# A change to a kernel

A Trainium2 kernel in raw Bass. Each change is traced through the code before it is run; then its result is given, and at the end why.

## The inputs

The reference program's inputs, by name, type and shape:

~~~text
x: float32 [16, 100, 512]
ctx_2048: float32 [16, 361, 512]
mask_1xSxS2_ff0: float32 [1, 100, 361]
L0_attn_w_q: float32 [512, 512]
L0_attn_w_k: float32 [512, 512]
L0_attn_w_v: float32 [512, 512]
L0_attn_w_o: float32 [512, 512]
L0_xattn_Wq: float32 [512, 2048]
L0_xattn_bq: float32 [2048]
L0_xattn_Wk: float32 [512, 512]
L0_xattn_bk: float32 [512]
L0_xattn_Wv: float32 [512, 512]
L0_xattn_bv: float32 [512]
L0_xattn_Wo: float32 [2048, 512]
L0_xattn_qn_w: float32 [128]
L0_xattn_kn_w: float32 [128]
L0_ffn_router_w: float32 [512, 8]
L0_ffn_router_b: float32 [8]
L0_ffn_expert_w: float32 [8, 512, 512]
L0_ffn_expert_b: float32 [8, 512]
L0_ffn_proj_w: float32 [512, 512]
L0_ffn_proj_b: float32 [512]
L0_ffn_norm_w: float32 [512]
~~~

## The kernel

This version passes the check below. Parts that the changes do not touch are left out, as marked.

~~~python
from collections import namedtuple
from contextlib import ExitStack
import concourse.bass as bass
from concourse import mybir
F32 = mybir.dt.float32
F32R = mybir.dt.float32r
U32 = mybir.dt.uint32
BF16 = mybir.dt.bfloat16
I32 = mybir.dt.int32
ALU = mybir.AluOpType
ACT = mybir.ActivationFunctionType
AX = mybir.AxisListType
P = 128
B, S, D = 16, 100, 512
DC = D // P
BIG = 3.0e38
LN_EPS = 1e-5
RMS_EPS = 1e-6
SH, SHD = 16, 32
SR = P // SHD
# ... lines 21 to 26 stand in the diff
SE = 361
KC, KT = 3, 121
SEP = KC * KT
SEQ = SE + 1
E = 8
NT = 13
# ... lines 33 to 52 left out
def keep_busy(pe, out, ident, count):
    for _ in range(count):
        pe.matmul(out, lhsT=ident[:], rhs=ident[:], start=True, stop=True)
Head = namedtuple("Head", "bank bk_s bk_in Wkh Wkl Wvh Wvl ctxr ctxh ctxl pieces w_raw w_hi w_lo ctx_in ctx_hi ctx_lo k_done")
def cross_attention_head(nc, sem, bank, bk_s, stage, Wk, Wv):
    with ExitStack() as alias:
        def sb(name, shape, dt=F32R):
            return alias.enter_context(nc.sbuf_tensor(name, shape, dt))
# ... lines 61 to 63 left out
    pieces = [(w[:, c:c + 2], stage[:, c // 2], h[:, c:c + 2], l[:, c:c + 2])
              for w, h, l in ((Wk, Wkh, Wkl), (Wv, Wvh, Wvl)) for c in range(0, DC, 2)]
    return Head(bank, bk_s, sem("b_bk_in"), Wkh, Wkl, Wvh, Wvl, ctxr, ctxh, ctxl, pieces, [sem("b_w_raw0"), sem("b_w_raw1")], sem("b_w_hi"), sem("b_w_lo"),
                [sem("ctx_in0"), sem("ctx_in1")], sem("ctx_hi"), sem("ctx_lo"), sem("k_done"))
def first_key_bank(bank, c):
    return bank[(0, 1, 7)[c]]
def self_attention_phase(nc, sem, head, ctxT, bk, x_nat, xT, w_q, w_k, w_v, w_o, Wq, bq, qn_w, kn_w, causal, ident, ident_s, qwork, x1_d, q_d, rs_d):
    with ExitStack() as ctx:
        def sb(name, shape, dt=F32):
            return ctx.enter_context(nc.sbuf_tensor(name, shape, dt))
        wq_s = sb("a_wq", [P, DC, D])
        wk_s = sb("a_wk", [P, DC, D])
# ... lines 76 to 79 left out
        with nc.sbuf_tensor("a_stage", [P, 2, DC, D], F32) as stage:
            pass
        x1Th[1], x1Tl[1] = sb("a_x1Th1", [P, DC, GT], F32R), sb("a_x1Tl1", [P, DC, GT], F32R)
        qb = sb("a_qb", [P, 2, GB, XG, S])
# ... lines 84 to 93 left out
        with nc.sbuf_tensor("b_head_raw", [P, 2, 2, D], F32) as head_raw:
# ... lines 95 to 102 left out
        pT = sb("a_pT", [S, SR, DC, S])
# ... lines 104 to 110 left out
        bank = head.bank
        s_bank = bank[0:SR]
        consts, w_raw, w_hi, w_lo = sem("a_consts"), [sem("a_w_raw0"), sem("a_w_raw1")], sem("a_w_hi"), sem("a_w_lo")
        wq_in, wk_in = [[sem(f"a_{w}_in{m}") for m in range(DC)] for w in ("wq", "wk")]
# ... lines 115 to 117 left out
        qs_done, ks_done, qs_ev = sem("qs_done"), sem("ks_done"), sem("qs_ev")
        kn_ev, ks_ev = sem("kn_ev"), sem("ks_ev")
        sc_done, t_rdy, p_rdy = sem("sc_done"), sem("t_rdy"), sem("p_rdy")
        pt_done, pt_ev, v_done, v_ev = sem("pt_done"), sem("pt_ev"), sem("v_done"), sem("v_ev")
# ... lines 122 to 128 left out
        pieces = [(w_v, wvh[:], wvl[:]), (w_o, woh[:], wol[:])]
        pieces += [(Wq[n], Wqh[:, n], Wql[:, n]) for n in range(4)]
        NPAIR = B // 2
        NQ = B // GB * XH
        TAIL = HB * (B - GB) - 1
        def heads(i):
            return [m if m >= 0 else None for m in range(HB * (i - GB) - 1, HB * (i - GB) + HB - 1)]
        def q_bank(m):
            return bank[4 + m % 2]
        def ss_bank(u):
            return bank[6] if XG * u + XG < TAIL else bank[2 + u % 2]
        def p_bank(pair, is_q, half):
            return bank[4 + half] if pair else bank[half if is_q else 2 + half]
        block = ctx.enter_context(nc.Block())
        @block.sync
        def _(sp):
            def store_four(u):
                group, kv = u // XKV, u % XKV
                sp.wait_ge(q_ev, XG * u + XG)
                for b in range(GB):
                    sp.dma_start(q_d[(GB * group + b) * XKV + kv], qb[:, u % 2, b].rearrange("p h t -> p (h t)")).then_inc(q_out[u % 2], 16)
                sp.wait_ge(qrs_set, u + 1)
                for r in range(XG):
                    dst = rs_d[GB * group:GB * (group + 1), kv, r, :].unsqueeze(0)
                    sp.dma_start(dst, qrs[r * SHD:r * SHD + 1, :].rearrange("p (b t) -> p b t", b=GB)).then_inc(rs_out, 16)
# ... lines 154 to 159 left out
            for dst, src, loaded in ((wk_s, w_k, wk_in), (wq_s, w_q, wq_in)):
                for m in range(DC):
                    sp.dma_start(dst[:, :, m * P:(m + 1) * P], src[:, :, m * P:(m + 1) * P]).then_inc(loaded[m], 16)
            sp.dma_start(qkw_s[:, 0:1], qn_w).then_inc(consts, 16)
            sp.dma_start(qkw_s[:, 1:2], kn_w).then_inc(consts, 16)
            sp.dma_start(ident_s[:], ident).then_inc(consts, 16)
            sp.dma_start(stage[:, 0], pieces[0][0]).then_inc(w_raw[0], 16)
            sp.dma_start(xs[:], x_nat[0]).then_inc(x_in, 16)
            sp.dma_start(stage[:, 1], pieces[1][0]).then_inc(w_raw[1], 16)
            sp.dma_start(bq_s[:], bq).then_inc(bq_in, 16)
            for i in range(B):
                if i % 2 == 0 and i // 2 + 1 < NPAIR:
                    sp.wait_ge(xT_lo, i // 2 + 1)
                    if i == 0:
                        sp.wait_ge(qs_done, 2)
                    sp.dma_start(xTr[:], xT[i // 2 + 1]).then_inc(xT_in, 16)
                if i >= 1:
                    sp.wait_ge(x1_rdy, i)
                    sp.dma_start(x1_d[i - 1], x1_s[:]).then_inc(x1_out, 16)
                    sp.wait_ge(ysum, i)
                    sp.dma_start(xs[:], x_nat[i]).then_inc(x_in, 16)
                if i == 0:
                    for n in range(2, len(pieces)):
                        sp.wait_ge(w_lo, n - 1)
                        sp.dma_start(stage[:, n % 2], pieces[n][0]).then_inc(w_raw[n % 2], 16)
                store_heads(heads(i))
            sp.dma_start(head.bk_s[:], bk.partition_broadcast(KT)).then_inc(head.bk_in, 16)
            sp.wait_ge(v_done, B)
            for n in range(2):
                sp.dma_start(head_raw[:, n], head.pieces[n][0]).then_inc(head.w_raw[n], 16)
            sp.wait_ge(x1_rdy, B)
            sp.dma_start(x1_d[B - 1], x1_s[:]).then_inc(x1_out, 16)
            sp.wait_ge(oT_done, B)
            sp.wait_ge(qx_done, XH * (B // GB - 1))
            for n in range(2):
                sp.dma_start(head.ctxr[:, n], ctxT[n]).then_inc(head.ctx_in[n], 16)
            for m in range(TAIL, NQ):
                if m % XG == XG - 1:
                    store_four(m // XG)
                for n in range(2):
                    if m == KV_FRAME[n] + 3:
                        sp.wait_ge(head.w_lo, n + 1)
                        sp.dma_start(head_raw[:, n], head.pieces[2 + n][0]).then_inc(head.w_raw[n], 16)
# ... lines 203 to 207 left out
            for slot in q_out:
                sp.wait_ge(slot, 16 * GB * NQ // XG // 2)
        @block.tensor
        def _(pe):
            def project(pair, w, ms, loaded):
                is_q = w is wq_s
                pe.wait_ge(xT_in, 16 * (pair + 1))
                for m in ms:
                    if pair and m % 2 == 0:
                        wait(pe, sq_set, HB * (2 * pair - 2 + is_q - GB) - 1 + m // 2)
                    if pair == 0:
                        pe.wait_ge(loaded[m], 16)
                    for c in range(DC):
                        mm = pe.matmul(p_bank(pair, is_q, m // 2)[:, m % 2 * 2 * S:(m % 2 + 1) * 2 * S],
                                       lhsT=w[:, c, m * P:(m + 1) * P], rhs=xTr[:, c, :], start=c == 0, stop=c == DC - 1)
                    if m % 2:
                        mm.then_inc(qs_done if is_q else ks_done, 1)
            def query_head(m):
                group, kv, cols = m // XH, m // XG % XKV, slice(m % XG * XHD, (m % XG + 1) * XHD)
                if m % XH == 0:
                    pe.wait_ge(x1T_lo, GB * (group + 1))
                if group == 0 and m % XG == 0:
                    pe.wait_ge(w_lo, 3 + kv)
                if m >= 2:
                    pe.wait_ge(sq_set, m - 1)
                product3(pe, q_bank(m)[:, 0:GT], lambda c: Wqh[:, kv, c, cols], lambda c: Wql[:, kv, c, cols],
                         lambda c: x1Th[group % 2][:, c, :], lambda c: x1Tl[group % 2][:, c, :], range(DC)).then_inc(qx_done, 1)
            def square_sums(u):
# ... lines 236 to 238 left out
                if ss_bank(u) is not bank[6]:
# ... lines 240 to 244 left out
            def transpose_x1(b):
                pe.wait_ge(x1_rdy, b + 1)
                for c in range(DC):
                    mm = pe.transpose(bank[6][:, c * S:(c + 1) * S], x1_s[:, c * P:(c + 1) * P], ident_s[0:S, 0:S])
                mm.then_inc(x1T_done, 1)
            def context_keys(c):
                pe.wait_ge(head.ctx_lo, c + 1)
# ... lines 252 to 279 stand in the diff
                product3(pe, bank[7][0:S, :], lambda c: xTh[:, c, cols], lambda c: xTl[:, c, cols],
                         lambda c: wvh[:, c, :], lambda c: wvl[:, c, :], range(2), last=False)
                if i > GB:
                    transpose_x1(i - 1)
                product3(pe, bank[7][0:S, :], lambda c: xTh[:, c, cols], lambda c: xTl[:, c, cols],
                         lambda c: wvh[:, c, :], lambda c: wvl[:, c, :], range(2, DC), first=False).then_inc(v_done, 1)
                if 1 <= i <= GB:
                    transpose_x1(i - 1)
                if pair + 1 < NPAIR:
                    project(pair + 1, (wk_s, wq_s)[par], range(DC), (wk_in, wq_in)[par])
# ... lines 290 to 297 stand in the diff
                    mm.then_inc(pt_done, 1)
                if m[2] is not None:
                    if pair + 1 < NPAIR:
                        pe.wait_ge((kn_ev, qs_ev)[par], 2 * (pair + 1) + 1)
                        query_head(m[1])
                        pe.wait_ge((kn_ev, qs_ev)[par], 2 * (pair + 1) + 2)
                    query_head(m[2])
                pe.wait_ge(v_ev, i + 1)
                pe.wait_ge(pt_ev, 4 * i + SR)
                for c in range(DC):
                    for r in range(SR):
                        h = SR * c + r
# ... lines 310 to 315 stand in the diff
                    square_sums(m[0] // XG)
                if m[3] is not None:
                    query_head(m[3])
                if m[0] is not None:
                    pe.wait_ge(ln_set, m[0] // XG + 1)
                pe.wait_ge(oT_lo, i + 1)
                if i == 0:
                    pe.wait_ge(w_lo, 2)
                product3(pe, bank[6][0:S, :], lambda c: oTh[:, c, :], lambda c: oTl[:, c, :],
# ... lines 325 to 327 left out
            keep_busy(pe, bank[3][:, 0:P], ident_s, 8)
            transpose_x1(B - 1)
            keep_busy(pe, bank[3][:, 0:P], ident_s, 8)
# ... lines 331 to 339 left out
        def _(act):
            def split_hi(n):
                act.wait_ge(w_raw[n % 2], 16 * (n // 2 + 1))
                act.activation(pieces[n][1], stage[:, n % 2], ACT.Copy).then_inc(w_hi, 1)
            def context_weights_hi(n):
                act.wait_ge(head.w_raw[n % 2], 16 * (n // 2 + 1))
                act.activation(head.pieces[n][2], head_raw[:, n % 2], ACT.Copy).then_inc(head.w_hi, 1)
            def scaled_q(pair, half):
                act.wait_ge(qs_done, 2 * pair + half + 1)
                act.activation(qTs[:, 2 * half:2 * half + 2].rearrange("p c t -> p (c t)"), p_bank(pair, True, half)[:, 0:4 * S], ACT.Copy,
                               scale=float(SHD) ** -0.5).then_inc(qs_ev, 1)
# ... lines 351 to 360 left out
            def probs_T(i, r):
                act.wait_ge(pt_done, 4 * i + r + 1)
                act.activation(pT[:, r].rearrange("k c t -> k (c t)"), s_bank[r][0:S, 0:DC * S], ACT.Copy).then_inc(pt_ev, 1)
            def rows_hi(b):
                par = b // GB % 2
                act.wait_ge(x1T_done, b + 1)
                if b == GB:
                    act.wait_ge(w_lo, len(pieces))
                if b % GB == 0 and b >= 2 * GB:
                    act.wait_ge(qx_done, XH * (b // GB - 1))
                act.activation(x1Th[par][:, :, b % GB * S:(b % GB + 1) * S],
                               bank[6][:, 0:DC * S].rearrange("p (c t) -> p c t", c=DC), ACT.Copy).then_inc(x1T_hi, 1)
# ... lines 373 to 379 left out
            def roots(u):
                act.wait_ge(ss_done, u + 1)
                wait(act, rs_out, 16 * XG * u)
                act.activation(qrs[:], ss_bank(u)[:, 0:GT], ACT.Ln, bias=rms_eps_s[:, 0:1]).then_inc(ln_set, 1)
                act.wait_ge(ln_set, u + 1)
# ... lines 385 to 394 stand in the diff
                pair, par = i // 2, i % 2
# ... lines 396 to 436 stand in the diff
            rows_hi(B - 1)
            for m in range(t + 1, NQ):
                head_squares(m)
                if m % XG == 0:
                    roots(m // XG - 1)
# ... lines 442 to 445 left out
        def _(dve):
            def split_lo(n):
                dve.wait_ge(w_hi, n + 1)
                dve.tensor_tensor(pieces[n][2], stage[:, n % 2], pieces[n][1].bitcast(F32),
                                  ALU.subtract).then_inc(w_lo, 1)
            def context_weights_lo(n):
                dve.wait_ge(head.w_hi, n + 1)
                dve.tensor_tensor(head.pieces[n][3], head_raw[:, n % 2], head.pieces[n][2].bitcast(F32),
                                  ALU.subtract).then_inc(head.w_lo, 1)
            def copy_k(pair, half):
                dve.wait_ge(ks_done, 2 * pair + half + 1)
                dve.tensor_copy(kTn[:, 2 * half:2 * half + 2].rearrange("p c t -> p (c t)"),
                                p_bank(pair, False, half)[:, 0:4 * S]).then_inc(kn_ev, 1)
# ... lines 459 to 461 left out
            def masked(i, r):
                dve.wait_ge(sc_done, 4 * i + r + 1)
                dve.memset(carry[:, r:r + 1], 0.0)
                for c in range(DC):
                    h = r * DC + c
                    t = dve.tensor_tensor_reduce(out=probs[:, r, c, :], in0=s_bank[r][0:S, c * S:(c + 1) * S],
                                                 in1=causal_s[:], scale=-1.0, scalar=BIG, op0=ALU.add,
                                                 op1=ALU.min, accum_out=nmax[:, h:h + 1])
                t.then_inc(t_rdy, 1)
# ... lines 471 to 476 stand in the diff
                dve.wait_ge(y_done, b + 1)
                dve.tensor_tensor(x1_s[:], bank[6][0:S, :], xs[:], ALU.add).then_inc(ysum, 1)
            def statistics(b):
                dve.wait_ge(ysum, b + 1)
                dve.bn_stats(stat[:], x1_s[:]).then_inc(stat_set, 1)
                dve.wait_ge(stat_set, b + 1)
                dve.memset(carry[:, SR:SR + 1], 0.0)
                dve.bn_aggr(mv[:], stat[:]).then_inc(mv_set, 1)
            def apply_norm(b):
                dve.wait_ge(rstd_set, 2 * (b + 1))
                dve.tensor_scalar(x1_s[:], x1_s[:], mv[:, 0:1], rstd[:, 0:1], ALU.subtract, ALU.mult).then_inc(x1_rdy, 1)
            def rows_lo(b):
                par, cols = b // GB % 2, slice(b % GB * S, (b % GB + 1) * S)
                dve.wait_ge(x1T_hi, b + 1)
                dve.tensor_tensor(x1Tl[par][:, :, cols], bank[6][:, 0:DC * S].rearrange("p (c t) -> p c t", c=DC),
                                  x1Th[par][:, :, cols].bitcast(F32), ALU.subtract).then_inc(x1T_lo, 1)
            def queries(m):
                if m is None:
                    return
                u = m // XG
                dve.wait_ge(qx_done, m + 1)
                if m == 0:
                    dve.wait_ge(w_lo, len(pieces))
                if m % XG == 0:
                    wait(dve, q_out[u % 2], 16 * GB * (u // 2))
                dve.tensor_scalar(qb[:, u % 2, :, m % XG, :], q_bank(m)[:, 0:GT].rearrange("p (b t) -> p b t", b=GB),
                                  bq_s[:, m % XH:m % XH + 1], qkw_s[:, 3:4], ALU.add, ALU.mult).then_inc(q_ev, 1)
# ... lines 504 to 510 left out
            dve.wait_ge(consts, 48)
            dve.tensor_tensor(qkw_s[:, 2:3], qkw_s[:, 0:1], qkw_s[:, 1:2], ALU.mult).then_inc(qkw_set, 1)
            dve.wait_ge(qkw_set, 1)
            dve.tensor_scalar(qkw_s[:, 3:4], qkw_s[:, 2:3], float(XHD) ** 0.5, None, ALU.mult).then_inc(qkw_set, 1)
            dve.memset(ones_s[:], 1.0).then_inc(ones_set, 1)
            split_lo(0)
            split_lo(1)
            dve.wait_ge(bq_in, 16)
            dve.wait_ge(qkw_set, 2)
# ... lines 520 to 552 stand in the diff
                dve.tensor_tensor(oTl[:].rearrange("p c t -> p (c t)"), bank[7][:, 0:DC * S],
                                  oTh[:].bitcast(F32).rearrange("p c t -> p (c t)"), ALU.subtract).then_inc(oT_lo, 1)
                if pair + 1 < NPAIR:
                    if par == 0:
                        if i < GB:
                            dve.wait_ge(ks_ev, pair + 1)
                            copy_k(pair + 1, 0)
# ... lines 560 to 567 stand in the diff
            statistics(B - 1)
            apply_norm(B - 1)
            queries(t)
            rows_lo(B - 1)
            for m in range(t + 1, NQ):
                queries(m)
# ... lines 574 to 576 left out
        def _(pool):
            def keys_in_place(pair):
                pool.wait_ge(kn_ev, 2 * (pair + 1))
                pool.tensor_tensor(pcarry[:], half_s[:, 0:1], half_s[:, 0:1], ALU.add)
                pool.tensor_scalar(kTs[:].rearrange("p c t -> p (c t)"), kTn[:].rearrange("p c t -> p (c t)"), 1.0, 1.0,
                                   ALU.mult, ALU.mult).then_inc(ks_ev, 1)
# ... lines 583 to 592 left out
            def row_root(b):
                pool.wait_ge(mv_set, b + 1)
                pool.tensor_tensor(rstd[:], mv[:, 1:2], ln_eps_s[0:S, :], ALU.add).then_inc(rstd_set, 1)
                pool.wait_ge(rstd_set, 2 * b + 1)
                pool.tensor_tensor(rstd[:], rstd[:], half_s[0:S, 0:1], ALU.pow).then_inc(rstd_set, 1)
            pool.wait_ge(half_set, 3)
# ... lines 599 to 607 stand in the diff
                if par == 1 and pair + 1 < NPAIR:
                    pool.wait_ge(sc_done, 4 * i + 4)
                    keys_in_place(pair + 1)
            t = TAIL
            row_root(B - 1)
            for m in range(t + 1, NQ):
                if m - 1 in CTX_FRAME:
                    split_context(CTX_FRAME.index(m - 1))
def cross_attention_phase(nc, sem, head, stage, ctxT, Wo, bv, mask, ident_s, router_w, router_b, route_c, expert_w, Ehl, x1_d, q_d, rs_d, x2_d):
    with ExitStack() as ctx:
        def sb(name, shape, dt=F32):
            return ctx.enter_context(nc.sbuf_tensor(name, shape, dt))
# ... lines 620 to 636 left out
        with nc.sbuf_tensor("b_q_raw", [P, 2, 2, XG * S], F32) as q_raw:
# ... lines 638 to 640 left out
        with nc.sbuf_tensor("b_equal", [S, (B - 1) * E * E], F32) as equal_s:
            pass
        kTh = sb("b_kTh", [P, 2, XKV, SEP + 1], F32R)
        with nc.sbuf_tensor("b_above", [S, (B - 1) * E * E], F32) as above_s:
# ... lines 645 to 653 left out
        bank = head.bank
        s_bank, t_bank, o_bank, kv_bank, y_bank = bank[0:2], bank[2:4], bank[4], bank[5:7], bank[7]
        bk_in, consts, set_up = head.bk_in, sem("b_consts"), sem("b_set_up")
        w_raw, w_hi, w_lo = head.w_raw, head.w_hi, head.w_lo
# ... lines 658 to 661 left out
        pt_done, pt_hi, pt_lo = sem("b_pt_done"), sem("b_pt_hi"), sem("b_pt_lo")
# ... lines 663 to 670 left out
        tri_s = route_const(stage, 3)
        e_raw, e_hi, e_lo = [sem(f"b_e_raw{n}") for n in range(2 * PRE)], sem("b_e_hi"), sem("b_e_lo")
        rw_s = stage[:, 0, 0, 0:DC * E].rearrange("p (c e) -> p c e", e=E)
        rb_s = stage[0:S, 0, 0, DC * E:(DC + 1) * E]
        x2T = stage[:, 0, 1, 0:DC * S]
        logits_s, rank_s, cst = router_logits(stage), router_ranks(stage), route_consts(stage)
        KV_PIECES = len(head.pieces)
        pieces = [(piece[0], piece[2], piece[3]) for piece in head.pieces]
        pieces += [(Wo[:, c:c + 2], Woh[:, c:c + 2], Wol[:, c:c + 2]) for c in range(0, XH, 2)]
# ... lines 680 to 693 left out
        def key_bank(jn, c):
            return first_key_bank(bank, c) if isinstance(jn, int) and jn == 0 else kv_bank[KEY_BANK[c]]
# ... lines 696 to 701 left out
        def _(sp):
# ... lines 703 to 713 left out
            def load_weights(n):
                if n >= 2:
                    sp.wait_ge(w_lo, n - 1)
                sp.dma_start(stage[:, n % 2], pieces[n][0]).then_inc(w_raw[n % 2], 16)
            load_q(0, 0, 0)
            sp.dma_start(bv_s[:], bv).then_inc(consts, 16)
            sp.dma_start(mask_s[:], mask).then_inc(consts, 16)
            def body(j, par):
# ... lines 722 to 752 left out
                if first:
                    load_weights(KV_PIECES + 6)
                    load_weights(KV_PIECES + 7)
                    sp.wait_ge(w_lo, len(pieces))
# ... lines 757 to 761 left out
        def _(pe):
            def scores(j, s, h, par):
                if h == 0:
                    pe.wait_ge(q_lo, 4 * j + s + 1)
                    if s == 0:
                        pe.wait_ge(kt_lo, 3 * (j + 1))
                wait(pe, t_rdy, 16 * j + 4 * s + h - 1)
                q = [q_s[:, s % 2, k, h * S:(h + 1) * S] for k in range(2)]
                k_ = [kTh[:, par, s, 0:SEQ], kTl[:, par, s, 0:SEQ]]
                product3(pe, s_bank[h % 2][0:S, 0:SEQ], lambda c: q[0], lambda c: q[1],
                         lambda c: k_[0], lambda c: k_[1], range(1)).then_inc(s_done, 1)
            def transpose_probs(n, s, c):
# ... lines 774 to 778 left out
                for h in range(XG):
                    mm = pe.transpose(t_bank[c % 2][0:KT, h * S:(h + 1) * S],
                                      probs[:, s % 2, h, c * KT:(c + 1) * KT], ident_s[0:S, 0:S])
                mm.then_inc(pt_done, 1)
            def values_product(n, kv, j):
# ... lines 784 to 787 left out
                cols = slice(kv * XHD, (kv + 1) * XHD)
                product3(pe, o_bank[:, 0:XG * S], lambda c: Vh[:, c, cols], lambda c: Vl[:, c, cols],
# ... lines 790 to 795 left out
            def keys(jn, c, chunks=range(DC)):
                if chunks[0] == 0:
# ... lines 798 to 800 left out
                    elif not (isinstance(jn, int) and jn == 0):
# ... lines 802 to 807 left out
            def transpose_keys(jn, c):
                if c == 1:
                    pe.wait_ge(kt_lo, 3 * jn + 1)
                    if isinstance(jn, int) and jn == 1:
                        keep_busy(pe, kv_bank[KEY_T_BANK[c]][:, 0:P], ident_s, 7)
                pe.wait_ge(k_rdy, 3 * jn + c + 1)
                for kv in range(XKV):
                    mm = pe.transpose(kv_bank[KEY_T_BANK[c]][:, kv * KT:(kv + 1) * KT],
                                      kn[:, c % 2, kv * XHD:(kv + 1) * XHD], ident_s[0:KT, 0:KT])
                mm.then_inc(kt_done, 1)
            def output(j, kv, heads=range(XG)):
                if heads[0] == 0:
                    pe.wait_ge(o_lo, 4 * j + kv + 1)
                if kv == 0 and heads[0] == 0:
                    wait(pe, ysum, j)
                mm = product3(pe, y_bank[0:S, :], lambda h: oTh[:, kv, h * S:(h + 1) * S],
                              lambda h: oTl[:, kv, h * S:(h + 1) * S], lambda h: Woh[:, XG * kv + h, :],
                              lambda h: Wol[:, XG * kv + h, :], heads, first=kv == 0 and heads[0] == 0,
                              last=kv == XKV - 1 and heads[-1] == XG - 1)
                if kv == XKV - 1 and heads[-1] == XG - 1:
                    mm.then_inc(y_done, 1)
            def transpose_x2(b):
                pe.wait_ge(x2_rdy, b + 1)
                for c in range(DC):
                    mm = pe.transpose(kv_bank[0][:, c * S:(c + 1) * S], y_s[:, c * P:(c + 1) * P], ident_s[0:S, 0:S])
# ... lines 833 to 841 left out
            pe.wait_ge(w_lo, KV_PIECES)
# ... lines 843 to 848 left out
            def body(j, par):
                first, last, past = kinds(j)
                for s in range(1 if past else 4):
# ... lines 852 to 860 left out
                    for h in range(3):
                        if now:
                            scores(j, s, h, par)
                        if first and s == 1 and h == 0:
                            keep_busy(pe, kv_bank[0][:, 0:P], ident_s, 16)
# ... lines 866 to 872 left out
                    if now:
                        scores(j, s, 3, par)
# ... lines 875 to 881 left out
                    if s >= 2 and first:
                        pe.wait_ge(w_lo, KV_PIECES + 2 * (s - 1))
# ... lines 884 to 907 left out
                elif first:
                    pe.wait_ge(w_lo, len(pieces))
            over_batches(pe, body)
        @block.scalar
        def _(act):
            def split_hi(n):
                act.wait_ge(w_raw[n % 2], 16 * (n // 2 + 1))
                act.activation(pieces[n][1], stage[:, n % 2], ACT.Copy).then_inc(w_hi, 1)
            def keys_hi(jn, c, par):
                act.wait_ge(kt_done, 3 * jn + c + 1)
                act.activation(kTh[:, par, :, c * KT:(c + 1) * KT],
# ... lines 919 to 923 left out
            def probs_hi(n, c):
                act.wait_ge(pt_done, 3 * n + c + 1)
# ... lines 926 to 935 left out
            def x2_transposed(b):
                act.wait_ge(rt_done, b + 1)
                wait(act, lg_done, b)
                if isinstance(b, int) and b == 0:
                    act.wait_ge(w_lo, len(pieces))
# ... lines 941 to 951 left out
            act.wait_ge(consts, 32)
            def body(j, par):
                first, last, past = kinds(j)
                for s in range(1 if past else 4):
# ... lines 956 to 966 left out
                    if first:
                        for k in range(2):
                            split_hi(KV_PIECES + 2 * s + k)
# ... lines 970 to 980 left out
                    if s in (2, 3) and not last:
                        keys_hi(j + 1, s - 2, 1 - par)
                    if s == 3 and not last:
                        keys_hi(j + 1, 2, 1 - par)
# ... lines 985 to 988 left out
        def _(dve):
            def split_lo(n):
                dve.wait_ge(w_hi, n + 1)
                dve.tensor_tensor(pieces[n][2], stage[:, n % 2], pieces[n][1].bitcast(F32),
                                  ALU.subtract).then_inc(w_lo, 1)
# ... lines 994 to 1011 left out
            def keys_lo(jn, c, par):
                dve.wait_ge(kt_hi, 3 * jn + c + 1)
                cols = slice(c * KT, (c + 1) * KT)
                dve.tensor_tensor(kTl[:, par, :, cols],
                                  kv_bank[KEY_T_BANK[c]][:, 0:XKV * KT].rearrange("d (k t) -> d k t", k=XKV),
                                  kTh[:, par, :, cols].bitcast(F32), ALU.subtract).then_inc(kt_lo, 1)
# ... lines 1018 to 1025 left out
            def masked(j, s, h):
                dve.wait_ge(s_done, 16 * j + 4 * s + h + 1)
                dve.memset(carry[:, h:h + 1], 0.0)
                dve.tensor_tensor_reduce(out=probs[:, s % 2, h, 0:SE], in0=s_bank[h % 2][0:S, 0:SE], in1=mask_s[:],
                                         scale=-1.0, scalar=BIG, op0=ALU.add, op1=ALU.min,
                                         accum_out=nmax[:, s % 2, h:h + 1]).then_inc(t_rdy, 1)
            def invert_sums(j, s, h):
                dve.wait_ge(e_rdy, 16 * j + 4 * s + h + 2)
                dve.reciprocal(rinv[:, s % 2, h:h + 2], psums[:, s % 2, h:h + 2]).then_inc(ri_set, 1)
            def queries(n):
                if n < 4 * B:
                    dve.wait_ge(q_in[n % 2], 32 * (n // 2 + 1))
                    dve.tensor_tensor(q_raw[:, n % 2, 1], q_raw[:, n % 2, 1], q_raw[:, n % 2, 0], ALU.mult).then_inc(q_rdy, 1)
# ... lines 1039 to 1042 left out
            queries(0)
# ... lines 1044 to 1056 left out
            dve.wait_ge(consts, 32)
            def body(j, par):
                first, last, past = kinds(j)
                for s in range(1 if past else 4):
                    n, before, now = 4 * j + s, not (first and s == 0), not past
                    for h in range(3):
# ... lines 1063 to 1066 left out
                        if s == 3 and h == 0 and not last:
                            keys_lo(j + 1, 0, 1 - par)
# ... lines 1069 to 1072 left out
                    if now:
                        queries(n + 1)
                        masked(j, s, 3)
                        invert_sums(j, s, 0)
                        if s in (2, 3) and not last:
                            key_norm(j + 1, s - 2)
                        invert_sums(j, s, 2)
                    if first:
                        for k in range(2):
                            split_lo(KV_PIECES + 2 * s + k)
# ... lines 1083 to 1088 left out
                    if s == 3 and not first:
                        apply_norm(j - 1)
# ... lines 1091 to 1101 left out
                    if s == 3 and not last:
                        keys_lo(j + 1, 1, 1 - par)
                        keys_lo(j + 1, 2, 1 - par)
                    if s == 3 and not first:
                        dve.wait_ge(x2_out, 16 * j)
                if past:
# ... lines 1108 to 1111 left out
                    apply_norm(j - 1)
# ... lines 1113 to 1151 left out
            def apply_norm(j):
                dve.wait_ge(rstd_set, 2 * (j + 1))
                dve.tensor_scalar(y_s[:], y_s[:], mv[:, 0:1], rstd[:, 0:1], ALU.subtract,
                                  ALU.mult).then_inc(x2_rdy, 1)
            over_batches(dve, body)
        @block.gpsimd
        def _(pool):
# ... lines 1159 to 1192 left out
            def body(j, par):
# ... lines 1194 to 1227 left out
def expert_alias(nc, expert_w, split, count, phase):
    pieces = []
    with ExitStack() as raw:
        low = []
        for e in range(count):
            raw.enter_context(nc.sbuf_tensor(f"{phase}_Eskip{e}", [P, DC, D], F32))
            low.append(raw.enter_context(nc.sbuf_tensor(f"{phase}_Eraw{e}", [P, DC, D], F32)))
    return [split_piece(expert_w[e], low[e], split[:, e], k) for e in range(count) for k in range(2)]
def split_piece(src, raw, hl, k):
    half = slice(2 * k, 2 * k + 2)
    return [src[:, half]] + [a[:, half].rearrange("p c d -> p (c d)") for a in (raw, hl[:, 0], hl[:, 1])]
def router_logits(stage):
    return stage[0:S, 1, 1, D - B * E:D].rearrange("p (b e) -> p b e", e=E)
def router_ranks(stage):
    return stage[0:S, 1, 0, P:P + B * E].rearrange("p (b e) -> p b e", e=E)
def route_consts(stage):
    return stage[:, 1, 1, 0:ROUTE_COLS]
def route_const(stage, k):
    return route_consts(stage)[0:S, ROUTE_SPANS[k][0]:ROUTE_SPANS[k][1]]
def feed_forward_phase(nc, sem, bank, stage, rank_set, x2_out, x2_d, y_d, pick_d, expert_w, Ehl, expert_b, proj_w, proj_b, norm_w,
                       ident_s, out):
    x2_f = x2_d.rearrange("b s d -> (b s) d")
    out_f = out.rearrange("b s d -> (b s) d")
    with ExitStack() as ctx:
        def sb(name, shape, dt=F32):
            return ctx.enter_context(nc.sbuf_tensor(name, shape, dt))
        with ExitStack() as tail:
            def tl(name, shape, dt=F32):
                return tail.enter_context(nc.sbuf_tensor(name, shape, dt))
# ... lines 1257 to 1261 left out
        pieces = expert_alias(nc, expert_w, Ehl, E, "c")
        sb("c_Eall", [P, E, 2, DC, D])
        below_s, iota_s, slot_s, tri_s, thr_s, tokid_s = [route_const(stage, k) for k in range(len(ROUTE_SPANS))]
# ... lines 1265 to 1268 left out
        nw_s, pb_s, ones_s = stage[:, 0, 0], stage[0:2 * BR, 0, 1], stage[:, 1, 0, 0:P]
# ... lines 1270 to 1274 left out
        logit, rank = router_logits(stage), router_ranks(stage)
        with ExitStack() as early:
            def rt(name, shape):
                return early.enter_context(nc.sbuf_tensor(name, shape, F32))
# ... lines 1279 to 1288 left out
        with nc.sbuf_tensor("c_cmp", [S, 2 * B, NT - 1], F32) as cmp_s, nc.sbuf_tensor("c_te_cmp", [1, NJ, E], F32) as te_cmp, \
                nc.sbuf_tensor("c_ntile", [S, E, NT], F32) as ntile:
            pass
        xgh, xgl = sb("c_xgh", [P, 2, DC, P], F32R), sb("c_xgl", [P, 2, DC, P], F32R)
        with nc.sbuf_tensor("c_Z", [S, 2 * B, 2, NJ], BF16) as Zs, nc.sbuf_tensor("c_by_pick", [S, 3, 2, B, E], F32) as by_pick:
            pass
        h_s, y_s = sb("c_h", [P, 2, D]), sb("c_y", [P, 2, D])
        with nc.sbuf_tensor("c_Q", [S, 2 * B, P], BF16) as Qs, nc.sbuf_tensor("c_Zone", [S, 2 * B, NJ], BF16) as Zone:
            pass
        with nc.sbuf_tensor("c_Pskip", [P, DC, D], F32), nc.sbuf_tensor("c_Praw", [P, DC, D], F32) as Praw:
            pass
        Phl = sb("c_Phl", [P, 2, DC, D], F32R)
        t_bank, h_bank, p_bank = bank[0:2], bank[2:4], bank[2:4]
        in_bank, all_bank, tok_bank = bank[5:8]
        x2_in, eb_in = [sem(f"c_x2_in{k}") for k in range(5)], sem("c_eb_in")
        set_up, pick_out, pick_in = sem("c_set_up"), sem("c_pick_out"), sem("c_pick_in")
        w_raw, w_hi, w_lo = [sem(f"c_w_raw{k}") for k in range(18)], sem("c_w_hi"), [sem("c_w_lo_pool"), sem("c_w_lo_dve")]
# ... lines 1306 to 1316 left out
        pieces += [split_piece(proj_w, Praw, Phl, k) for k in range(2)]
        NP = len(pieces)
# ... lines 1319 to 1326 left out
        def _(sp):
            def load_piece(n):
                raw = pieces[n][1].rearrange("p (c d) -> p c d", c=2)
                sp.dma_start(raw, pieces[n][0]).then_inc(w_raw[n], 16)
# ... lines 1331 to 1367 left out
        def _(pe):
# ... lines 1369 to 1380 left out
            def transpose_slots(j):
                pe.wait_ge(xg_in[j % (2 * NG)], 16 * (j // (2 * NG) + 1))
                for c in range(DC):
                    mm = pe.transpose(t_bank[j % 2][:, c * P:(c + 1) * P], xg[:, j % (2 * NG), c * P:(c + 1) * P], ident_s[:])
# ... lines 1385 to 1389 left out
            for j in range(NJ):
# ... lines 1391 to 1395 left out
                if PRE <= j < E:
                    pe.wait_ge(w_lo[0], j - PRE + 1)
                    pe.wait_ge(w_lo[1], j - PRE + 1)
# ... lines 1399 to 1406 left out
            def transpose_combined(t):
                pe.wait_ge(c_rdy, t + 1)
                n = rows(t)
                for c in range(DC):
                    mm = pe.transpose(t_bank[t % 2][:, c * P:c * P + n], r_s[0:n, 0, t, c * P:(c + 1) * P], ident_s[0:n, 0:n])
                mm.then_inc(ct_done, 1)
            keep_busy(pe, t_bank[0][:, 0:P], ident_s, 44)
            pe.wait_ge(h_rdy, NJ)
            pe.wait_ge(pb_split, 3)
            pe.wait_ge(w_lo[0], E - PRE + 2)
            transpose_combined(0)
            for t in range(NT):
                if 2 <= t and t + 1 < NT:
                    transpose_combined(t + 1)
                if t == 0:
                    keep_busy(pe, p_bank[0][:, 0:P], ident_s, 5)
# ... lines 1423 to 1433 left out
        def _(act):
            def split_hi(n):
                act.wait_ge(w_raw[n], 16)
                act.activation(pieces[n][2], pieces[n][1], ACT.Copy).then_inc(w_hi, 1)
# ... lines 1438 to 1440 left out
            for n in range(2 * PRE, 2 * LATE):
                split_hi(n)
# ... lines 1443 to 1447 left out
            for j in range(NJ):
                if j + 1 < NJ:
                    slots_hi(j + 1)
                if 1 <= j <= 4:
                    split_hi(2 * LATE + j - 1)
# ... lines 1453 to 1455 left out
                if j == E + 4:
                    split_hi(2 * E)
                    split_hi(2 * E + 1)
# ... lines 1459 to 1499 left out
        def _(dve):
# ... lines 1501 to 1570 left out
            def split_lo(n):
                dve.wait_ge(w_hi, n + 1 - 2 * PRE)
                dve.tensor_tensor(pieces[n][3], pieces[n][1], pieces[n][2].bitcast(F32), ALU.subtract).then_inc(w_lo[1], 1)
# ... lines 1574 to 1577 left out
            split_lo(2 * PRE + 1)
# ... lines 1579 to 1596 left out
            split_lo(2 * PRE + 3)
            slots_lo(0)
            dve.wait_ge(eb_in, 16)
            for j in range(NJ):
                if j == 0:
                    split_lo(2 * PRE + 5)
                if j + 1 < NJ:
                    slots_lo(j + 1)
                if j in (3, 5):
                    split_lo(2 * LATE + j - 2)
# ... lines 1607 to 1621 left out
            def residual(t):
                n = rows(t)
                dve.wait_ge(p_done, t + 1)
                if t % 3 == 0:
                    dve.wait_ge(x2_in[t // 3], 16)
                dve.tensor_tensor(u_s[0:n, t], p_bank[t % 2][0:n, :], x2_tile(t), ALU.add).then_inc(u_rdy, 1)
# ... lines 1628 to 1656 left out
            for t in range(NT + 4):
# ... lines 1658 to 1665 left out
                if 1 <= t <= NT:
                    residual(t - 1)
# ... lines 1668 to 1674 left out
        def _(pool):
            def split_lo(n):
                pool.wait_ge(w_hi, n + 1 - 2 * PRE)
                pool.tensor_tensor(pieces[n][3], pieces[n][1], pieces[n][2].bitcast(F32), ALU.subtract).then_inc(w_lo[0], 1)
# ... lines 1679 to 1727 left out
def build(nc, args, out):
# ... lines 1729 to 1738 left out
    with ExitStack() as ctx:
        def sem(name):
            return ctx.enter_context(nc.semaphore(name))
        a = args
        with nc.sbuf_tensor("a_qsq", [P, SQ, GT], F32) as qsq, nc.sbuf_tensor("a_ones", [P, SHD], F32) as ones_s:
            pass
        stage = ctx.enter_context(nc.sbuf_tensor("stage", [P, 2, 2, D], F32))
        ident_s = ctx.enter_context(nc.sbuf_tensor("ident", [P, P], F32))
        bk_s = ctx.enter_context(nc.sbuf_tensor("bk", [KT, XKV * XHD], F32))
        with nc.sbuf_tensor("Esplit", [P, E, 2, DC, D], F32R) as Ehl:
            pass
        bank = [ctx.enter_context(nc.psum_tensor(f"bank{k}", [P, 512], F32)) for k in range(8)]
        head = cross_attention_head(nc, sem, bank, bk_s, stage, a["Wk"], a["Wv"])
# ... lines 1752 to 1755 left out
        rank_set, x2_out = cross_attention_phase(nc, sem, head, stage, a["ctxT"], a["Wo"], a["bv"],
# ... lines 1757 to 1759 left out
        feed_forward_phase(nc, sem, bank, stage, rank_set, x2_out, x2_d, y_d, pick_d, a["expert_w"], Ehl, a["expert_b"], a["proj_w"],
# ... lines 1761 to 1818 left out
~~~

## The check

Each version is built for the chip and then run in the instruction-level simulator with its race detector on. The run must end, and the outputs must be finite and agree with the reference within bounds. A version can fail by a data race, a semaphore race, a deadlock, NaN or inf, wrong values, a read of memory that it has not written, or a refusal by the build. The simulator fills memory that was never written with NaN and refuses most reads of bytes that still belong to an earlier tile.

## Change 1, to the kernel above

~~~diff
--- before.py
+++ after.py
@@ -21,6 +21,7 @@
 GB, HB = 4, 4
 GT = GB * S
 SQ = 5
+WQ_SPLITS = ((), (2,), (3, 4), (5,))
 KV_FRAME, CTX_FRAME = (50, 52, 59, 61), (48, 50, 57)
 XH, XKV, XHD = 16, 4, 128
 XG = XH // XKV
@@ -252,28 +253,32 @@
                 pe.wait_ge(head.w_lo, 2)
                 product3(pe, first_key_bank(bank, c)[0:KT, :], lambda i: head.ctxh[:, c, i, :], lambda i: head.ctxl[:, c, i, :],
                          lambda i: head.Wkh[:, i, :], lambda i: head.Wkl[:, i, :], range(DC)).then_inc(head.k_done, 1)
-            project(0, wk_s, range(DC), wk_in)
-            project(0, wq_s, range(DC), wq_in)
-            pe.wait_ge(consts, 48)
-            for i in range(B):
-                pair, par = i // 2, i % 2
-                m = heads(i)
-                pe.wait_ge(qs_ev, 2 * (pair + 1))
-                pe.wait_ge(ks_ev, pair + 1)
-                if par == 1 and pair + 1 < NPAIR:
-                    pe.wait_ge(kn_ev, 2 * (pair + 2))
-                cols = slice(par * S, (par + 1) * S)
+            def scores(i):
+                pe.wait_ge(qs_ev, 2 * (i // 2 + 1))
+                pe.wait_ge(ks_ev, i // 2 + 1)
+                cols = slice(i % 2 * S, (i % 2 + 1) * S)
                 for c in range(DC):
                     for r in range(SR):
                         mm = pe.matmul(s_bank[r][0:S, c * S:(c + 1) * S], lhsT=qTs[r * SHD:(r + 1) * SHD, c, cols],
                                        rhs=kTs[r * SHD:(r + 1) * SHD, c, cols], start=True, stop=True)
                         if c == DC - 1:
                             mm.then_inc(sc_done, 1)
+            project(0, wk_s, range(DC), wk_in)
+            project(0, wq_s, range(DC), wq_in)
+            scores(0)
+            pe.wait_ge(consts, 48)
+            for i in range(B):
+                pair, par = i // 2, i % 2
+                m = heads(i)
+                if i > GB:
+                    scores(i)
+                if par == 1 and pair + 1 < NPAIR:
+                    pe.wait_ge(kn_ev, 2 * (pair + 2))
+                cols = slice(par * S, (par + 1) * S)
                 if m[0] is not None:
                     query_head(m[0])
                 pe.wait_ge(xT_lo, pair + 1)
                 if i == 0:
-                    keep_busy(pe, bank[6][:, 0:P], ident_s, 8)
                     pe.wait_ge(w_lo, 1)
                 else:
                     pe.wait_ge(oT_lo, i)
@@ -290,8 +295,6 @@
                 elif m[1] is not None:
                     query_head(m[1])
                 for r in range(SR):
-                    if i == 0:
-                        keep_busy(pe, bank[6][:, 0:P], ident_s, 4 if r else 8)
                     pe.wait_ge(pn_rdy, 4 * i + r + 1)
                     for c in range(DC):
                         mm = pe.transpose(s_bank[r][0:S, c * S:(c + 1) * S], probs[:, r, c, :], ident_s[0:S, 0:S])
@@ -310,6 +313,8 @@
                         mm = pe.matmul(bank[7][r * SHD:(r + 1) * SHD, c * S:(c + 1) * S],
                                        lhsT=v_s[:, h * SHD:(h + 1) * SHD], rhs=pT[:, r, c, :], start=True, stop=True)
                 mm.then_inc(oT_done, 1)
+                if i < GB:
+                    scores(i + 1)
                 if i >= 1:
                     pe.wait_ge(x1T_lo, i)
                 if m[0] is not None:
@@ -385,10 +390,10 @@
                 act.activation(qrs[:], qrs[:], ACT.Exp, scale=-0.5).then_inc(qrs_set, 1)
             act.preload_act_table_set("natural_log_exp_and_others")
             split_xT(0)
+            split_hi(0)
             scaled_q(0, 0)
+            split_hi(1)
             scaled_q(0, 1)
-            split_hi(0)
-            split_hi(1)
             act.wait_ge(half_set, 3)
             act.wait_ge(bq_in, 16)
             for i in range(B):
@@ -396,41 +401,40 @@
                 m = heads(i)
                 exponent(i, 0)
                 exponent(i, 1)
-                if i >= 1:
+                if i > GB:
                     rows_hi(i - 1)
                 head_squares(m[0])
                 exponent(i, 2)
                 exponent(i, 3)
-                if i == 1:
-                    split_hi(5)
+                if 1 <= i <= GB:
+                    rows_hi(i - 1)
                 act.wait_ge(v_done, i + 1)
                 act.activation(v_s[:], bank[7][0:S, :], ACT.Copy).then_inc(v_ev, 1)
+                for n in WQ_SPLITS[i] if i < GB else ():
+                    split_hi(n)
                 if i >= GB and par == 1 and pair + 1 < NPAIR:
                     scaled_q(pair + 1, 0)
                     scaled_q(pair + 1, 1)
                 probs_T(i, 0)
-                probs_T(i, 1)
+                if i >= GB:
+                    probs_T(i, 1)
                 if pair + 1 == NPAIR:
                     head_squares(m[1])
                 probs_T(i, 2)
-                probs_T(i, 3)
+                if i >= GB:
+                    probs_T(i, 3)
+                elif par == 1:
+                    scaled_q(pair + 1, 0)
+                    scaled_q(pair + 1, 1)
                 if pair + 1 < NPAIR:
                     head_squares(m[1])
-                if i == 0:
-                    split_hi(2)
                 act.wait_ge(oT_done, i + 1)
                 act.activation(oTh[:].rearrange("p c t -> p (c t)"), bank[7][:, 0:DC * S], ACT.Copy).then_inc(oT_hi, 1)
                 head_squares(m[2])
                 if m[0] is not None:
                     roots(m[0] // XG)
-                if i < GB and par == 1:
-                    scaled_q(pair + 1, 0)
-                    scaled_q(pair + 1, 1)
                 if par == 1 and pair + 1 < NPAIR:
                     split_xT(pair + 1)
-                if i == 0:
-                    split_hi(3)
-                    split_hi(4)
                 head_squares(m[3])
             t = TAIL
             head_squares(t)
@@ -471,6 +475,9 @@
             def invert_sums(i, r):
                 dve.wait_ge(p_rdy, 4 * i + r + 1)
                 dve.reciprocal(rinv[:, r], psums[:, r]).then_inc(rinv_set, 1)
+            def probs_T(i, r):
+                dve.wait_ge(pt_done, 4 * i + r + 1)
+                dve.tensor_copy(pT[:, r].rearrange("k c t -> k (c t)"), s_bank[r][0:S, 0:DC * S]).then_inc(pt_ev, 1)
             def residual(b):
                 wait(dve, x1_out, 16 * b)
                 dve.wait_ge(x_in, 16 * (b + 1))
@@ -520,33 +527,45 @@
             for i in range(B):
                 pair, par = i // 2, i % 2
                 m = heads(i)
-                if i >= 1:
+                if i > GB:
                     residual(i - 1)
                 masked(i, 0)
-                if i >= 1:
+                if i > GB:
                     statistics(i - 1)
                 masked(i, 1)
-                if i >= 1:
+                if i > GB:
                     apply_norm(i - 1)
                 masked(i, 2)
-                invert_sums(i, 0)
+                if i > GB:
+                    invert_sums(i, 0)
                 masked(i, 3)
-                queries(m[0])
-                invert_sums(i, 1)
-                if i >= 1:
+                if 1 <= i <= GB:
+                    invert_sums(i, 0)
+                    residual(i - 1)
+                    statistics(i - 1)
+                    invert_sums(i, 1)
+                    apply_norm(i - 1)
+                    invert_sums(i, 2)
                     rows_lo(i - 1)
-                if i == 1:
-                    split_lo(4)
-                invert_sums(i, 2)
+                elif i == 0:
+                    invert_sums(i, 0)
+                    invert_sums(i, 1)
+                    invert_sums(i, 2)
+                else:
+                    queries(m[0])
+                    invert_sums(i, 1)
+                    rows_lo(i - 1)
+                    invert_sums(i, 2)
                 invert_sums(i, 3)
                 if i >= GB and par == 0 and pair + 1 < NPAIR:
                     dve.wait_ge(ks_ev, pair + 1)
                     copy_k(pair + 1, 0)
                     copy_k(pair + 1, 1)
-                if i == 0:
-                    split_lo(2)
-                if i == 1:
-                    split_lo(5)
+                if i < GB:
+                    for n in WQ_SPLITS[i]:
+                        split_lo(n)
+                    probs_T(i, 1)
+                    probs_T(i, 3)
                 queries(m[1])
                 queries(m[2])
                 dve.wait_ge(oT_hi, i + 1)
@@ -560,8 +579,6 @@
                             copy_k(pair + 1, 1)
                     else:
                         split_xT(pair + 1)
-                if i == 0:
-                    split_lo(3)
                 queries(m[3])
             t = TAIL
             residual(B - 1)
@@ -599,9 +616,11 @@
             keys_in_place(0)
             for i in range(B):
                 pair, par = i // 2, i % 2
-                if i >= 1:
+                if i > GB:
                     row_root(i - 1)
                 normalise(i, 0)
+                if 1 <= i <= GB:
+                    row_root(i - 1)
                 normalise(i, 1)
                 normalise(i, 2)
                 normalise(i, 3)
~~~

### Trace

1. The hunks, in order.
   - Constants: `WQ_SPLITS = ((), (2,), (3, 4), (5,))` gives the iteration in which each query weight piece is split.
   - PE, first hunk: the score matmuls become `scores(i)`. It is called for 0 before the loop and at the top for `i > GB`. The `keep_busy` on bank 6 goes. It touches banks 0-3, qTs, kTs, sc_done.
   - PE, second hunk: the `keep_busy` between probability transposes goes.
   - PE, third hunk: `scores(i + 1)` after the oT matmuls for `i < GB`.
   - ACT prologue: `split_hi(0)` and `split_hi(1)` are interleaved with `scaled_q`.
   - ACT loop: rows_hi moves for 1..GB, splits 2-5 move to iterations 1-3, probs_T 1 and 3 leave ACT for `i < GB`, scaled_q moves earlier.
   - DVE: a new `probs_T` (pT, banks 1 and 3, pt_ev). residual, statistics and apply_norm move behind the four `masked` for 1..GB, and splits 2-5 move to iterations 1-3.
   - Pool: `row_root(i - 1)` moves behind `normalise(i, 0)` for 1..GB.

2. Are all scores issued once? With GB = 4: 0 before the loop, 1, 2, 3, 4 at the ends of iterations 0-3, and 5..15 at the tops. That is sixteen, with sc_done values 4(i+1) unchanged.

3. Can `scores(i + 1)` overwrite a bank still in use? It writes banks 0-3, whose last content is the transposed probabilities. PE has already passed `pe.wait_ge(pt_ev, 4 * i + SR)` in the same iteration, so all four copies out are complete. probs is next written by `masked(i + 1, r)`, which waits for sc_done, and PE issues that after the transposes that read probs. Matmuls complete in program order by the Trainium skill's TensorE page. This closes.

4. Is pt_ev, now raised by ACT (r = 0, 2) and DVE (r = 1, 3), a race? The printed wait values are 4, 8, 12, ..., the full count of an iteration. The transposes of iteration i+1 stand behind that wait in PE order, so no later increment can stand in for an earlier one. The new copy reads fp32 from PSUM and writes SBUF, which VectorE may do. It closes.

5. Do scores of the next pair find their operands? For `scores(2)` at the end of i = 1, the waits are qs_ev >= 4 and ks_ev >= 2.
   - qs_ev: ACT runs `scaled_q(1, 0)` and `scaled_q(1, 1)` in i = 1 before oTh, with qs_done 3 and 4 from `project(1, wq_s)` earlier in PE's i = 1. `scores(1)`, the last reader of the old qTs, precedes that project on PE.
   - ks_ev: `copy_k(1, ...)` runs at the end of DVE's i = 0, and Pool's `keys_in_place(1)` waits for sc_done >= 8, supplied by `scores(1)` in i = 0.
   
   No cycle here.

6. The prologue: `split_hi(0)` and `split_hi(1)` need w_raw[0] and w_raw[1] at 16. SP issues both loads before its loop with no printed wait among them. `scores(0)` before the consts wait uses qTs and kTs, not ident_s. Both close.

7. Does SP keep up with the later splits? pieces holds w_v, w_o and Wq[0..3], so length 6. SP, unchanged and only in its iteration i = 0, runs
   `for n in range(2, len(pieces)):` with `sp.wait_ge(w_lo, n - 1)`.
   - n = 2 waits for w_lo >= 1, met by `split_lo(0)`.
   - n = 3 waits for 2, met by `split_lo(1)`.
   - n = 4 waits for 3, met by `split_lo(2)`.
   - n = 5 waits for 4, met by `split_lo(3)`.
   
   Before the change split_lo(2) and split_lo(3) both sat in DVE's i = 0. Now `WQ_SPLITS[1]` puts split_lo(2) in i = 1 and `WQ_SPLITS[2]` puts split_lo(3) in i = 2. SP therefore remains in its i = 0 until DVE is well into i = 2. Does anything DVE or ACT needs before that come from SP's i = 1?

8. DVE i = 1 first. `residual(0)` waits for x_in >= 16, loaded in SP's prologue, and `wait(dve, x1_out, 0)`, which asks for nothing outstanding. y_done 1 comes from PE's i = 0, whose `pe.wait_ge(w_lo, 2)` is met by the two prologue splits. Then apply_norm(0) raises x1_rdy to 1. split_hi(2) on ACT needs w_raw[0] >= 32, from SP's n = 2 load, already released. split_lo(2) makes w_lo 3 and SP issues n = 4. Iteration 1 can go through.

9. DVE i = 2. In its order: `masked(2, 0..3)`, `invert_sums(2, 0)`, then `residual(1)`, all before `for n in WQ_SPLITS[i]`. `residual(1)` runs `wait(dve, x1_out, 16)` and `dve.wait_ge(x_in, 32)`.
   - x1_out 16 comes from `sp.dma_start(x1_d[i - 1], x1_s[:])` in SP's i = 1.
   - x_in 32 comes from `sp.dma_start(xs[:], x_nat[i])` in SP's i = 1, behind `sp.wait_ge(ysum, 1)`.
   
   SP is still in i = 0 at n = 5, waiting for w_lo >= 4. w_lo is 3. The fourth increment is split_lo(3), behind residual(1) on the same DVE queue. DVE waits for SP and SP waits for DVE.

10. Could another line break the ring? In the printed lines of this phase only `split_lo` raises this w_lo, and head.w_lo is a separate semaphore of another name. No other printed line raises x_in past 16 or x1_out before SP's i = 1. ACT cannot help either: its split_hi(3) in i = 2 stands behind `rows_hi(1)`, which waits for x1T_done 2, hence x1_rdy 2, hence residual(1). The ring does not depend on timing.

11. Pool: `row_root(b)` after `normalise(i, 0)` waits for mv_set b + 1. In iteration 1 DVE reaches statistics after invert_sums(1, 0) alone, which normalise(1, 0) needs, so that reorder is consistent.

12. Weighing: bank reuse, the two-engine pt_ev and the early scores all close on printed waits, and no earlier fault appears in iterations 0 and 1. The stalled ring of w_lo, x_in and x1_out in iteration 2 is certain on every schedule. The forecast is a hang in the self-attention phase, with SP at `w_lo >= 4` and DVE in `residual(1)`.

Verdict before the run: it deadlocks (chance of passing: 3 in 100).

### Result

The version deadlocked.

~~~text
DeadlockException: Deadlock detected!
simulate(): machine quiescent with 63 timeline(s) still parked — deadlock:
  core 0 I-3179: parked on SemWait { wait: SyncWait { sync_type: semaphore, id: 155, ant_name: Some("x1T_done"), wait_mode: sem_ge_imm, wait_value: Some(2), wait_reg: None }, receive_overhead_ns: 8 }
  core 0 I-4095: parked on SemWait { wait: SyncWait { sync_type: semaphore, id: 164, ant_name: Some("x1_out"), wait_mode: sem_ge_imm, wait_value: Some(16), wait_reg: None }, receive_overhead_ns: 11 }
  core 0 I-4978: parked on SemWait { wait: SyncWait { sync_type: semaphore, id: 152, ant_name: Some("mv_set"), wait_mode: sem_ge_imm, wait_value: Some(2), wait_reg: None }, receive_overhead_ns: 35 }
[cut]
~~~

## Trying a fix

Steps 7 to 9 hold: the printed parks are DVE's residual(1) at x1_out 16, ACT's rows_hi(1) at x1T_done 2 and Pool's row_root(1) at mv_set 2. SP's line is cut. SP must release each load after its split without holding back iteration 1's transfers.

~~~diff
--- before.py
+++ after.py
@@ -180,6 +180,6 @@
                     sp.wait_ge(ysum, i)
                     sp.dma_start(xs[:], x_nat[i]).then_inc(x_in, 16)
-                if i == 0:
-                    for n in range(2, len(pieces)):
+                if i < 3:
+                    for n in ((2, 3), (4,), (5,))[i]:
                         sp.wait_ge(w_lo, n - 1)
                         sp.dma_start(stage[:, n % 2], pieces[n][0]).then_inc(w_raw[n % 2], 16)
~~~

SP now waits for w_lo 3 in iteration 1 and w_lo 4 in iteration 2, each after that iteration's x1 store and xs load. Piece 4 arrives before its split in iteration 2, piece 5 before iteration 3. Stage reuse and the w_raw counts 16, 32, 48 stay the same. The remaining risk is a race or wait in left-out lines, which the deadlock hid, among the reordered scores and norms; the printed waits close. Chance of passing: 88 in 100.

The patched version passed the check.

The run confirms that the check passes with the reordered scores, norms and splits all kept; no chip ran it. The patch cures the fault: loads 4 and 5 now follow the transfers of trips 1 and 2 that DVE needs before the matching splits. No part of the change is given up. It adds no wait in front of SP's `xT` load of trip 2: that load stood behind `w_lo` at 4 in trip 0 and now stands behind `w_lo` at 3. The ring ran through load 5's wait alone; load 4's wait for 3 is met in iteration 1 in either place.

## Why change 1 failed

The rule, from the code, is that an in-order queue cannot reach an increment that stands behind its own wait, when that wait needs a later entry of the queue that is waiting for the increment. Before the change SP's first trip was safe because `split_lo(2)` and `split_lo(3)` ran in DVE's iteration 0. A chip would hang too (not run); the Trainium skill's page on debugging hangs names unsatisfiable waits as a cause.

The trace in hindsight. Steps 7 to 9 decided it, and they hold: the recount of `w_lo` gives 3 after iteration 1, and the fourth increment stands behind `residual(1)`. The ACT stall that step 10 derives appears in the message. Step 11 clears Pool's order in iteration 1; its `row_root(1)` is parked only because `statistics(1)` stands behind `residual(1)`.

The patched version keeps the early scores and the two-engine `pt_ev`, so the closings of steps 3, 4 and 5 are borne out in the simulator; that says nothing about a chip. Step 6 rests on a prologue whose neighbouring lines are partly left out, as its word "printed" admits. No second fault showed.

To carry over. When a change moves the consumers of a staged load to later iterations, walk the untouched loading queue too: for each of its waits, check that the increment it needs does not stand behind something that queue issues only after that wait.
